# A change to a kernel

A Trainium2 kernel in raw Bass. Each change is traced through the code before it is run; then its result is given, and at the end why.

## The kernel

This version passes the check below. Parts that the changes do not touch are left out, as marked.

~~~python
from contextlib import ExitStack, contextmanager
import concourse.bass as bass
import numpy as np
from concourse import mybir
F32 = mybir.dt.float32
ACT = mybir.ActivationFunctionType
ALU = mybir.AluOpType
AX = mybir.AxisListType
P = 128
B = 2
T = 256
C = 256
# ... lines 13 to 17 left out
S = 4096
ST = S // P
E = 8
# ... lines 21 to 24 left out
def stage(nc, *names):
    with ExitStack() as es:
        sems = [es.enter_context(nc.semaphore(n)) for n in names]
        nums = [s.num for s in sems]
# ... lines 29 to 31 left out
class Steps:
    def __init__(self, engine, done):
        self.engine, self.done, self.n = engine, done, 0
    def __call__(self, instruction):
        self.n += 1
        instruction.then_inc(self.done, 1)
        self.engine.wait_ge(self.done, self.n)
# ... lines 39 to 73 left out
def normalize(nc, K, X, xn, xnT, eps, rms=False, w=None):
    with pool(nc, f"nrm{nc.next_id()}") as p:
# ... lines 76 to 80 left out
        shift = p.sb("shift", [P, NT])
        sq = p.sb("sq", [P, C])
        psT = p.ps("psT", [P, KC, 512])
        with stage(nc, "dve_step", "var_ready", "sd_ready", "rows_ready", "turned", "stored") as \
                (block, dve_step, var_ready, sd_ready, rows_ready, turned, stored):
            @block.vector
            def _(dve):
# ... lines 88 to 96 left out
                if rms:
                    step(nc.vector.tensor_tensor(shift[:], mv[:, :, 0], mv[:, :, 0], ALU.mult))
                    step(nc.vector.tensor_tensor(shift[:], shift[:], mv[:, :, 1], ALU.add))
                    nc.vector.tensor_scalar(var[:], shift[:], eps, None, ALU.add).then_inc(var_ready, 1)
# ... lines 101 to 127 left out
def gemms(nc, K, jobs, ring=4):
# ... lines 129 to 175 left out
def project_T(W, n_out, xT, evac, engine, cols=NTOK, kc=KC):
    return [(P, cols, [(W[:, k, m * P:(m + 1) * P], xT[:, k, 0:cols]) for k in range(kc)], evac(m), engine)
            for m in range(n_out // P)]
def project_rows(W, n_out, xT, evac, engine, bias=None, tiles=NT, kc=KC, ones=None):
# ... lines 180 to 191 left out
def store_parts(nc, K, jobs, SLOTS=6):
# ... lines 193 to 236 left out
                                            ALU.subtract).then_inc(third_ready, 1)
                for n, (m, w, _, bias, _) in enumerate(jobs):
                    dve.wait_ge(first_ready, n + 1)
                    if n >= 2:
                        dve.wait_ge(third_ready, n - 1)
                    dst, src, first = left[0:m, n % 2, 0:w], banks[0:m, n % RING, 0:w], parts[0:m, n % SLOTS, 0, 0:w]
                    if bias is None:
                        nc.vector.tensor_tensor(dst, src, first, ALU.subtract).then_inc(rest_ready, 1)
                    else:
                        nc.vector.scalar_tensor_tensor(out=dst, in0=src, scalar=bias, in1=first, op0=ALU.add, op1=ALU.subtract).then_inc(rest_ready, 1)
                    if n:
                        third(n - 1)
                third(len(jobs) - 1)
            @block.sync
            def _(sp):
                for n, (m, w, _, _, dst) in enumerate(jobs):
                    sp.wait_ge(third_ready, n + 1)
                    sp.dma_start(dst, parts[0:m, n % SLOTS, :, 0:w]).then_inc(stored[n % SLOTS], 16)
                for i in range(min(SLOTS, len(jobs))):
                    sp.wait_ge(stored[i], 16 * len(range(i, len(jobs), SLOTS)))
def key_pieces(dst, scratch, h, cols):
    return [(dst[i * D:(i + 1) * D], scratch[part, h * D:(h + 1) * D, cols]) for i, part in enumerate(K_PARTS)]
def stack_pieces(dst, scratch, parts, cols=slice(0, NTOK), c=0, chunks=1):
    return [(dst[i * D:(i + 1) * D], scratch[part, :, cols].rearrange("(h c d) n -> c d h n", c=chunks, d=D)[c])
            for i, part in enumerate(parts)]
class LongItem:
    heads = 1
    def __init__(self, n, key_tiles, q, k, v):
        self.n, self.key_tiles, self.q, self.k, self.v = n, key_tiles, q, k, v
        self.full = key_tiles // 8
        self.tail = key_tiles % 8
        self.units = -(-key_tiles // 4)
        self.parts = self.full + (1 if self.tail else 0)
    def maxima(self, s):
        if s < TB * self.full:
            t, c = s // self.full, s % self.full
            q = self.q[:, t * P:(t + 1) * P]
            mms = [(i * 512, q, self.k[:, c * 1024 + i * 512:c * 1024 + (i + 1) * 512]) for i in range(2)]
            return mms, (lambda ps: ps, lambda parts: parts[:, t, c:c + 1])
        w = self.tail * P
        mms = [(t * 512, self.q[:, t * P:(t + 1) * P], self.k[:, self.full * 1024:self.full * 1024 + w]) for t in range(TB)]
        return mms, (lambda ps: ps.rearrange("p (t n) -> p t n", t=TB)[:, :, 0:w], lambda parts: parts[:, :, self.full])
    def tiles(self, s):
        return range(4 * s, min(4 * s + 4, self.key_tiles))
    def scores(self, s):
        return [(i * T, self.k[:, kt * P:(kt + 1) * P], self.q) for i, kt in enumerate(self.tiles(s))]
    def values(self, s):
        return [(i * T, self.v(kt), kt % 4, kt < 4, kt >= self.key_tiles - 4) for i, kt in enumerate(self.tiles(s))]
    def combine(self):
        return [("comb", self.n % 4)]
def long_attention(nc, K, items, outs, scale, key_loads, next_loads, lead=2):
    N, n = len(items), items[0].units
    G = N * n
    COLS = items[0].heads * TB
    PARTS = items[0].parts
    GROUP = 4 // items[0].heads
    R = items[0].q.shape[0]
    SLOTS, NP, MR = 3, 3, 4
    ahead = n + lead
    order = [("max", a) for a in range(min(ahead, G))]
    for g in range(G):
        if g + ahead < G:
            order.append(("max", g + ahead))
        order.append(("score", g))
    place = {unit: i for i, unit in enumerate(order)}
    with pool(nc, f"sta{nc.next_id()}") as p:
        psS = p.ps("psS", [P, SLOTS, 1024])
        psO = p.ps("psO", [P, 2, T])
        psM = p.ps("psM", [P, 512])
        parts = p.sb("parts", [P, COLS, PARTS])
        neg = p.sb("neg", [P, COLS])
        rest = p.sb("rest", [P, COLS])
        split = p.sb("split", [P, MR, COLS, 3], BF16)
        probs = p.sb("probs", [P, NP, 1024])
        OT = p.sb("OT", [P, T])
        num = p.sb("num", [P, 2, T])
        den = p.sb("den", [P, 2, T])
        with stage(nc, "dve_step", "unit_ready", "max_taken", "max_split", "max_turned", "shifted", "probs_ready",
                   "probs_used", "o_copied", "combined", "n_copied", "sums_ready", "sums_read", "inverted", "out_ready",
                   "next_loaded", "keys0", "keys1", "keys2") as \
# ... lines 317 to 324 stand in the diff
                    if i >= 3:
                        sp.wait_ge(unit_ready, place["score", (i - 2) * n - 1] + 1)
                    for dst, src in key_loads(i):
                        sp.dma_start(dst, src).then_inc(keys[i % 3], 16)
                    if i == 2:
                        for dst, src in next_loads:
                            sp.dma_start(dst, src).then_inc(next_loaded, 16)
                sp.wait_ge(next_loaded, 16 * len(next_loads))
            @block.tensor
            def _(pe):
                def free_slot(at):
                    if at >= SLOTS:
                        kind, u = order[at - SLOTS]
                        pe.wait_ge(max_taken if kind == "max" else probs_ready, u + 1)
                def emit(kind, u):
                    at = place[kind, u]
                    free_slot(at)
                    item, s = items[u // n], u % n
                    mms = item.maxima(s)[0] if kind == "max" else item.scores(s)
                    for col, lhsT, rhs in mms:
                        last = nc.tensor.matmul(psS[:, at % SLOTS, col:col + rhs.shape[1]], lhsT, rhs, start=True, stop=True)
                    last.then_inc(unit_ready, 1)
                def maxima(u):
                    if u % n == 0:
                        i = u // n
                        pe.wait_ge(keys[i % 3], 16 * len(key_loads(i)) * (i // 3 + 1))
                    emit("max", u)
                def values(u):
                    pe.wait_ge(probs_ready, u + 1)
                    for col, v, group, first, final in items[u // n].values(u % n):
                        last = nc.tensor.matmul(psO[32 * group:32 * group + 32, 0, :], v, probs[:, u % NP, col:col + T],
                                                start=first, stop=final)
                    last.then_inc(probs_used, 1)
                def combine(h):
                    pe.wait_ge(o_copied, h + 1)
# ... lines 360 to 383 stand in the diff
                for g in range(G):
                    if g + ahead < G:
# ... lines 386 to 391 stand in the diff
                        if (g - 1) % n == 0 and h:
                            combine(h - 1)
                        values(g - 1)
                    if (g + 1) % n == 0 and (g + 1) // n < N:
# ... lines 396 to 401 stand in the diff
                def take(u):
                    at = place["max", u]
                    dve.wait_ge(unit_ready, at + 1)
                    item = items[u // n]
                    view, into = item.maxima(u % n)[1]
                    src = psS[:, at % SLOTS, :]
                    nc.vector.tensor_reduce(into(parts), view(src), AX.X, ALU.max).then_inc(max_taken, 1)
                    if (u + 1) % n == 0:
                        h = u // n
                        dve.wait_ge(max_taken, u + 1)
                        if h >= MR:
                            dve.wait_ge(max_turned, h - MR + 1)
                        m = split[:, h % MR, :, :]
                        step(nc.vector.tensor_reduce(neg[:], parts[:], AX.X, ALU.max, negate=True))
                        step(nc.vector.tensor_copy(m[:, :, 0], neg[:]))
                        step(nc.vector.tensor_tensor(rest[:], neg[:], m[:, :, 0], ALU.subtract))
                        step(nc.vector.tensor_copy(m[:, :, 1], rest[:]))
                        nc.vector.tensor_tensor(m[:, :, 2], rest[:], m[:, :, 1], ALU.subtract).then_inc(max_split, 1)
                def shift(h):
                    dve.wait_ge(max_turned, h + 1)
                    nc.vector.tensor_copy(items[h].q[SHIFT:SHIFT + 3, :], psM[SHIFT:SHIFT + 3, 0:COLS * P]).then_inc(shifted, 1)
                def invert(g):
                    dve.wait_ge(sums_read, g + 1)
                    nc.vector.reciprocal(den[:, g % 2, :], den[:, g % 2, :]).then_inc(inverted, 1)
                for u in range(min(ahead, G)):
                    take(u)
                shift(0)
                for g in range(G):
                    if g + ahead < G:
                        take(g + ahead)
                    if g > n and (g - 2) % n == 0 and (g - 2) // n % GROUP == 0:
                        invert((g - 2) // n // GROUP - 1)
                    if (g + 1) % n == 0 and (g + 1) // n < N:
                        shift((g + 1) // n)
                invert(N // GROUP - 1)
            @block.scalar
            def _(act):
                def copy_o(h):
                    act.wait_ge(probs_used, (h + 1) * n)
# ... lines 441 to 452 stand in the diff
                    h = (g - 1) // n
# ... lines 454 to 459 stand in the diff
                    act.wait_ge(unit_ready, place["score", g] + 1)
# ... lines 461 to 469 stand in the diff
                    gp.wait_ge(inverted, g + 1)
                    nc.gpsimd.tensor_tensor(outs[g], num[:, g % 2, :], den[:, g % 2, :], ALU.mult).then_inc(out_ready, 1)
                gp.wait_ge(out_ready, N // GROUP)
def short_attention(nc, K, q, k, values, outs, scale, mask, HP=2 * D):
    CHUNKS = HP // (2 * D)
    PAIRS = H // 2
    N = B * PAIRS
    GROUP = P // HP // 2
    SLOTS, NP, MR, LEAD = 3, 3, 4, 3
    order = [("max", u) for u in range(LEAD)]
    for u in range(N):
        if u + LEAD < N:
            order.append(("max", u + LEAD))
        order.append(("score", u))
    place = {unit: i for i, unit in enumerate(order)}
    heads = [[(u // PAIRS, u % PAIRS * 2 + j) for j in range(2)] for u in range(N)]
    def products(left, right, masks, u):
        out = []
        for j, (b, h) in enumerate(heads[u]):
            if mask:
                out.append((j * 512, K["ident16"], masks, True, False))
            for t in range(TB):
                for c in range(CHUNKS):
                    out.append((j * 512 + t * T, left(c, b, h)[:, t * P:(t + 1) * P], right(c, b, h), not mask and c == 0,
                                c == CHUNKS - 1 and (not mask or t == TB - 1)))
        return out
    with pool(nc, f"sht{nc.next_id()}") as p:
        psS = p.ps("psS", [P, SLOTS, 1024])
        psO = p.ps("psO", [P, 512])
        psM = p.ps("psM", [P, 512])
        neg = p.sb("neg", [P, 2 * TB])
        rest = p.sb("rest", [P, 2 * TB])
        split = p.sb("split", [P, MR, 2 * TB, 3], BF16)
        probs = p.sb("probs", [P, NP, 1024])
        num = p.sb("num", [P, 2, T])
        den = p.sb("den", [P, 2, T])
        with stage(nc, "dve_step", "unit_ready", "max_taken", "max_split", "max_turned", "shifted", "probs_ready",
                   "probs_used", "n_copied", "sums_ready", "sums_read", "inverted", "out_ready") as \
                (block, dve_step, unit_ready, max_taken, max_split, max_turned, shifted, probs_ready,
                 probs_used, n_copied, sums_ready, sums_read, inverted, out_ready):
            @block.tensor
            def _(pe):
                def emit(kind, u):
                    at = place[kind, u]
                    if at >= SLOTS:
                        before, v = order[at - SLOTS]
                        pe.wait_ge(max_taken if before == "max" else probs_ready, v + 1)
                    for col, lhsT, rhs, first, final in (products(q, k, K["mask16_q"], u) if kind == "max" else products(k, q, K["mask16_k"], u)):
                        last = nc.tensor.matmul(psS[:, at % SLOTS, col:col + rhs.shape[-1]], lhsT, rhs, start=first, stop=final)
                    last.then_inc(unit_ready, 1)
                def turn(u):
                    pe.wait_ge(max_split, u + 1)
                    if u:
                        pe.wait_ge(shifted, u)
                    if (u - 2) // GROUP > 0:
                        pe.wait_ge(sums_read, (u - 2) // GROUP)
                    for c in range(2 * TB):
                        last = nc.tensor.matmul(psM[SHIFT:SHIFT + 3, c * P:(c + 1) * P], split[:, u % MR, c, :], K["ident16"], start=True, stop=True)
                    last.then_inc(max_turned, 1)
                def values_product(u):
                    pe.wait_ge(probs_ready, u + 1)
                    if u % GROUP == 0 and u:
                        pe.wait_ge(n_copied, u // GROUP)
                    for kt in range(TB):
                        for j, (b, h) in enumerate(heads[u]):
                            row = HP * (h % (P // HP))
                            last = nc.tensor.matmul(psO[row:row + HP, 0:T], values(b, h, kt), probs[:, u % NP, j * 512 + kt * T:j * 512 + (kt + 1) * T],
                                                    start=kt == 0, stop=kt == TB - 1)
                    last.then_inc(probs_used, 1)
                def sums(g):
                    pe.wait_ge(n_copied, g + 1)
                    nc.tensor.matmul(psM[:, 0:T], K["sel"][HP], num[:, g % 2, :], start=True, stop=True).then_inc(sums_ready, 1)
                for u in range(LEAD):
                    emit("max", u)
                turn(0)
                for u in range(N):
# ... lines 546 to 554 stand in the diff
                        turn(u + 1)
                if (N - 1) % GROUP == 0:
                    sums((N - 1) // GROUP - 1)
                values_product(N - 1)
                sums(N // GROUP - 1)
            @block.vector
            def _(dve):
                step = Steps(dve, dve_step)
                def take(u):
                    dve.wait_ge(unit_ready, place["max", u] + 1)
                    nc.vector.tensor_reduce(neg[:], psS[:, place["max", u] % SLOTS, :].rearrange("p (i n) -> p i n", n=T),
                                            AX.X, ALU.max, negate=True).then_inc(max_taken, 1)
                    dve.wait_ge(max_taken, u + 1)
                    if u >= MR:
                        dve.wait_ge(max_turned, u - MR + 1)
                    m = split[:, u % MR, :, :]
                    step(nc.vector.tensor_copy(m[:, :, 0], neg[:]))
                    step(nc.vector.tensor_tensor(rest[:], neg[:], m[:, :, 0], ALU.subtract))
                    step(nc.vector.tensor_copy(m[:, :, 1], rest[:]))
                    nc.vector.tensor_tensor(m[:, :, 2], rest[:], m[:, :, 1], ALU.subtract).then_inc(max_split, 1)
                    dve.wait_ge(max_split, u + 1)
                def shift(u):
                    dve.wait_ge(max_turned, u + 1)
                    for j, (b, h) in enumerate(heads[u]):
                        last = nc.vector.tensor_copy(q(0, b, h)[SHIFT:SHIFT + 3, :], psM[SHIFT:SHIFT + 3, j * T:(j + 1) * T])
                    last.then_inc(shifted, 1)
                def invert(g):
                    dve.wait_ge(sums_read, g + 1)
                    nc.vector.reciprocal(den[:, g % 2, :], den[:, g % 2, :]).then_inc(inverted, 1)
                for u in range(LEAD):
                    take(u)
                shift(0)
                inverse = 0
                for u in range(N):
                    if u + LEAD < N:
                        take(u + LEAD)
                    if u >= 3 and (u - 2) % GROUP == 0:
                        invert((u - 2) // GROUP - 1)
                        inverse += 1
                    if u + 1 < N:
                        shift(u + 1)
                for g in range(inverse, N // GROUP):
                    invert(g)
            @block.scalar
            def _(act):
                def copy_numerators(g):
                    act.wait_ge(probs_used, (g + 1) * GROUP)
                    if g >= 2:
                        act.wait_ge(out_ready, g - 1)
                    nc.scalar.copy(num[:, g % 2, :], psO[:, 0:T]).then_inc(n_copied, 1)
                def copy_denominators(g):
                    act.wait_ge(sums_ready, g + 1)
                    nc.scalar.copy(den[:, g % 2, :], psM[:, 0:T]).then_inc(sums_read, 1)
                for u in range(N):
# ... lines 609 to 620 stand in the diff
                copy_numerators(N // GROUP - 1)
                copy_denominators(N // GROUP - 1)
            @block.gpsimd
            def _(gp):
                for g in range(N // GROUP):
                    gp.wait_ge(inverted, g + 1)
                    nc.gpsimd.tensor_tensor(outs(g), num[:, g % 2, :], den[:, g % 2, :], ALU.mult).then_inc(out_ready, 1)
                gp.wait_ge(out_ready, N // GROUP)
class Stacks:
    def __init__(self, nc, p, name, chunks=1, rows=PLAIN_ROWS):
        self.nc, self.chunks, self.rows = nc, chunks, rows
        self.scratch = [nc.dram_tensor(f"{name}_{n}_parts", (3, H * D * chunks, NTOK), BF16, kind="Internal").ap() for n in "qk"]
        self.tiles = [[p.sb(f"{n}S{c}", [rows if c == 0 else STACK, H, NTOK], BF16) for c in range(chunks)] for n in "qk"]
    def into(self, which, m):
        return self.scratch[which][:, m * P:(m + 1) * P, :].rearrange("s p n -> p s n")
    def load(self, K, tables=None):
        nc = self.nc
        qS, kS = self.tiles[0][0], self.tiles[1][0]
        pairs = [pair for which, parts in enumerate((Q_PARTS, K_PARTS)) for c in range(self.chunks)
                 for pair in stack_pieces(self.tiles[which][c], self.scratch[which], parts, c=c, chunks=self.chunks)]
        if tables is None:
            pairs += [(qS[SHIFT:], K["zeros_dram"].rearrange("s (h n) -> s h n", h=H)),
                      (kS[SHIFT:], K["ones_dram"].rearrange("s (h n) -> s h n", h=H))]
            load(nc, pairs)
        else:
            m = self.rows - SHIFT
            seqs = [slice(b * T, (b + 1) * T) for b in range(B)]
            load(nc, pairs,
                 [lambda s=s: nc.vector.tensor_copy(qS[SHIFT:, :, s], tables[SHIFT:self.rows, 0:H, :]) for s in seqs]
                 + [lambda s=s: nc.vector.tensor_copy(kS[SHIFT:, :, s], tables[SHIFT:self.rows, H:H + 1, :].to_broadcast([m, H, T])) for s in seqs])
    def attend(self, K, v, attT, scale, mask):
        HP = 2 * D * self.chunks
        per = P // HP
        groups = H // per
        short_attention(self.nc, K,
                        lambda c, b, h: self.tiles[0][c][:, h, b * T:(b + 1) * T], lambda c, b, h: self.tiles[1][c][:, h, b * T:(b + 1) * T],
                        lambda b, h, kt: v[:, b * TB + kt, h * HP:(h + 1) * HP],
                        lambda g: attT[:, g % groups, g // groups * T:(g // groups + 1) * T], scale, mask, HP)
class Weights:
    def __init__(self, nc, p, name, arrays, specs, also=(), vector=None, pool_engine=None):
        self.specs = specs[name]
        n = sum(int(np.prod(shape[1:])) for _, shape in self.specs.values())
        self.tile = p.sb("weights", [P, n])
        cut = [n * i // 4 for i in range(5)]
        load(nc, [(self.tile[:, a:b], arrays[name][:, a:b]) for a, b in zip(cut, cut[1:]) if b > a] + list(also), vector, pool_engine)
    def __getitem__(self, key):
        at, shape = self.specs[key]
        n = int(np.prod(shape[1:]))
        view = self.tile[0:shape[0], at:at + n]
        if len(shape) == 3:
            view = view.rearrange("p (k n) -> p k n", k=shape[1])
        return view
def add_to_residual(nc, K, X, W, attT, kc, bias):
    gemms(nc, K, project_rows(W, C, attT, lambda t: vadd(nc, X[:, t, :], X[:, t, :]), "v",
                           bias=bias, kc=kc, ones=K["ones"][0:1, :]))
def alibi_attention(nc, K, X, arrays, specs):
    with pool(nc, "l0a") as p:
        w = Weights(nc, p, "L0_attn", arrays, specs)
        xn = p.sb("xn", [P, NT, C])
        xnT = p.sb("xnT", [P, KC, NTOK])
        v = p.sb("v", [P, NT, 512])
        attT = p.sb("attT", [P, 4, NTOK])
        tables = p.sb("tables", [ALIBI_ROWS, H + 1, T])
        stacks = Stacks(nc, p, "L0_attn", rows=ALIBI_ROWS)
        load(nc, [(tables[SHIFT:], arrays["alibi"])])
        normalize(nc, K, X, xn, xnT, 1e-5)
        store_parts(nc, K, part_jobs(w["q"], C, xnT, w["bq"], stacks, 0) + part_jobs(w["k"], C, xnT, w["bk"], stacks, 1))
        gemms(nc, K, project_rows(w["v"], 512, xnT, lambda t: scopy(nc, v[:, t, :]), "s", bias=w["bv"], ones=K["ones"][0:1, :]))
        stacks.load(K, tables)
        stacks.attend(K, v, attT, 0.25, True)
        add_to_residual(nc, K, X, w["o"], attT, 4, w["bo"])
ALIBI_ROWS = PLAIN_ROWS + 6
def part_jobs(W, n_out, xT, bias, stacks, which, kc=KC, extra=None):
    return [(P, NTOK, [(W[:, k, m * P:(m + 1) * P], xT[:, k, :]) for k in range(kc)] + ([extra(m)] if extra else []),
             None if bias is None else bias[:, m:m + 1], stacks.into(which, m)) for m in range(n_out // P)]
def turn_all(K, rows, tiles, width, evac, engine):
    return [(P, P * min(4, tiles), [("turn", rows[:, t0 + t, k * P:(k + 1) * P], t * P) for t in range(min(4, tiles))],
             evac(k, t0), engine) for t0 in range(0, tiles, 4) for k in range(width // P)]
def cross_attention(nc, K, X, arrays, specs, name):
    raw = name == "L0_xattn"
# ... lines 701 to 977 left out
def hyperbolic_attention(nc, K, X, arrays, specs):
    NQ = 2 * H
    with pool(nc, "l1a") as p:
# ... lines 981 to 1078 left out
        with pool(nc, "l1c") as p1:
# ... lines 1080 to 1084 left out
            for b in range(B):
# ... lines 1086 to 1130 left out
                with stage(nc, "shifted", "exp_ready", "dve_step") as (block, shifted, exp_ready, dve_step):
                    @block.vector
                    def _(dve):
                        for i in range(4):
                            s = A[:, 4 * i:4 * i + 4, :].rearrange("p h (s n) -> p (h s) n", s=TB)
                            m = top[:, 4 * i:4 * i + 4, :].rearrange("p h s -> p (h s)").unsqueeze(2).to_broadcast([P, 4 * TB, T])
                            nc.vector.tensor_tensor(s, s, m, ALU.subtract).then_inc(shifted, 1)
# ... lines 1138 to 1148 left out
                    def _(act):
                        for i in range(4):
                            act.wait_ge(shifted, i + 1)
# ... lines 1152 to 1231 left out
def state_space(nc, K, X, arrays, specs):
    DI = 2 * C
    CH = DI // P
    NS = 16
    with pool(nc, "l2s") as p:
# ... lines 1237 to 1288 left out
        with pool(nc, "l2t") as p2:
# ... lines 1290 to 1296 left out
            with stage(nc, "spread", "input_ready", "decay_ready", "states_ready", "read_ready", "summed", "dve_step") as \
# ... lines 1298 to 1322 left out
                def _(dve):
                    N = NS * CH
# ... lines 1325 to 1331 left out
                    for i in range(N):
                        s, m = i // CH, i % CH
                        if i + 1 < N:
# ... lines 1335 to 1346 left out
                    dve.wait_ge(summed, N)
# ... lines 1348 to 1353 left out
def expert_choice(nc, K, X, arrays, specs):
    with pool(nc, "l2f") as p:
# ... lines 1356 to 1360 left out
        score = p.sb("score", [P, E, NT])
# ... lines 1362 to 1371 left out
        gemms(nc, K, project_rows(w["gate"], E, xnT, lambda t: (lambda ps, step: nc.scalar.activation(score[:, :, t], ps, ACT.Sigmoid)), "s"))
        gemms(nc, K, [(P, NTOK, [("turn", score[:, e, t:t + 1].to_broadcast([P, P]), t * P) for t in range(NT)], scopy(nc, scores[:, e, :]), "s")
                      for e in range(E)])
        with stage(nc, "dve_step", "counted") as (block, dve_step, counted):
            @block.vector
            def _(dve):
                step = Steps(dve, dve_step)
                for n in range(E * NT):
# ... lines 1380 to 1382 left out
                    nc.vector.tensor_scalar(junk[:, 0, :], scores[:, e, :], score[:, e, t:t + 1], 0.0, ALU.is_gt, ALU.add,
                                            accum_out=over[:, e, t:t + 1]).then_inc(counted, 1)
                    nc.vector.scalar_tensor_tensor(out=junk[:, 1, :], in0=scores[:, e, :], scalar=score[:, e, t:t + 1], in1=w["before"][:, t, :],
# ... lines 1386 to 1397 left out
        flat_score = score[:].rearrange("p e t -> p (e t)")
# ... lines 1399 to 1555 left out
def group_weights(nc, p, logit, gate):
# ... lines 1557 to 1560 left out
    with stage(nc, "dve_step", "shifted", "exp_ready") as (block, dve_step, shifted, exp_ready):
        @block.scalar
        def _(act):
            act.wait_ge(shifted, 2)
# ... lines 1565 to 1567 left out
        def _(dve):
# ... lines 1569 to 1577 left out
            V.tensor_tensor(gp[:], logit[:, :, 0:G], each(gmax[:], G), ALU.subtract).then_inc(shifted, 1)
            step(V.tensor_copy(ep[:], logit[:, :, G:G + E]))
            step(V.tensor_reduce(flat(emax), by_group(ep), AX.X, ALU.max))
            V.tensor_tensor(by_group(ep), by_group(ep), each(flat(emax), EG), ALU.subtract).then_inc(shifted, 1)
# ... lines 1582 to 1618 left out
def build(nc, x, out, arrays, specs, layers=None):
    with pool(nc, "top") as p:
        X = p.sb("X", [P, NT, C])
        const = Weights(nc, p, "consts", arrays, specs)
        K = {k: const[k] for k in specs["consts"]}
        K["sel"] = {32: K["sel32"], 64: K["sel64"]}
# ... lines 1625 to 1678 left out
def constants():
# ... lines 1680 to 1682 left out
    return {
        "ident": np.eye(P, dtype=np.float32),
        "sel32": (i[:, None] == i[None, :] // 32 * 32 + 16).astype(np.float32),
# ... lines 1686 to 1799 left out
        if layers is not None and name not in layers and name != "consts":
# ... lines 1801 to 1825 left out
~~~

## The check

Each version is built for the chip and then run in the instruction-level simulator with its race detector on. The run must end, and the outputs must be finite and agree with the reference within bounds. A version can fail by a data race, a semaphore race, a deadlock, NaN or inf, wrong values, a read of memory that it has not written, or a refusal by the build. The simulator fills memory that was never written with NaN and refuses most reads of bytes that still belong to an earlier tile. The race detector takes semaphore waits and drains, with what follows from them, as order. Queue order serves between TensorE's matmuls and transposes, except in the row-tile case below; on another engine it does not order a compute instruction's write after an earlier compute instruction's read, whatever the distance. It also counts as data races, when nothing orders them, two engines on one PSUM bank and 32-partition quadrant, reads included; two matmuls from different row tiles of one tiling mode into one bank and quadrant; and two Pool instructions in which different Q7 cores both read or both write the same 16 partitions, the cores being counted from each operand's start partition. A wait on an engine's compute instruction covers its earlier compute instructions. Most reads of SBUF or PSUM bytes last written under another tensor's name are refused, padding included.

## Change 1, to the kernel above

~~~diff
--- before.py
+++ after.py
@@ -317,8 +317,6 @@
                 (block, dve_step, unit_ready, max_taken, max_split, max_turned, shifted, probs_ready,
                  probs_used, o_copied, combined, n_copied, sums_ready, sums_read, inverted, out_ready,
                  next_loaded, *keys):
-            def group_of(h):
-                return h // GROUP
             @block.sync
             def _(sp):
                 for i in range(N):
@@ -360,24 +358,18 @@
                     for comb, row in items[h].combine():
                         last = nc.tensor.matmul(psO[32 * row:32 * row + 32, 1, :], K[comb], OT[:], start=True, stop=True)
                     last.then_inc(combined, 1)
-                    if (h + 1) % GROUP == 0:
-                        g = group_of(h)
-                        pe.wait_ge(n_copied, g + 1)
-                        pe.wait_ge(shifted, min(h + 2, N))
-                        nc.tensor.matmul(psM[:, 0:T], K["sel32"], num[:, g % 2, :], start=True, stop=True).then_inc(sums_ready, 1)
+                def sums(g):
+                    pe.wait_ge(n_copied, g + 1)
+                    nc.tensor.matmul(psM[:, 0:T], K["sel32"], num[:, g % 2, :], start=True, stop=True).then_inc(sums_ready, 1)
                 def turn(h):
                     pe.wait_ge(max_split, h + 1)
-                    done = group_count(h - 1)
-                    if done:
-                        pe.wait_ge(sums_read, done)
+                    if (h - 1) // GROUP > 0:
+                        pe.wait_ge(sums_read, (h - 1) // GROUP)
                     if h:
                         pe.wait_ge(shifted, h)
                     for c in range(COLS):
                         last = nc.tensor.matmul(psM[SHIFT:SHIFT + 3, c * P:(c + 1) * P], split[:, h % MR, c, :], K["ident16"], start=True, stop=True)
                     last.then_inc(max_turned, 1)
-                def group_count(h):
-                    last_combined = ((h + 1) * n - 2) // n - 1 if h >= 0 else -1
-                    return max(0, (last_combined + 1) // GROUP)
                 for u in range(min(ahead, G)):
                     maxima(u)
                 turn(0)
@@ -386,6 +378,8 @@
                         maxima(g + ahead)
                     if g % n == 0:
                         pe.wait_ge(shifted, g // n + 1)
+                    if g > n and (g - 2) % n == 0 and (g - 2) // n % GROUP == 0:
+                        sums((g - 2) // n // GROUP - 1)
                     emit("score", g)
                     if g >= 1:
                         h = (g - 1) // n
@@ -396,6 +390,7 @@
                         turn((g + 1) // n)
                 values(G - 1)
                 combine(N - 1)
+                sums(N // GROUP - 1)
             @block.vector
             def _(dve):
                 step = Steps(dve, dve_step)
@@ -441,12 +436,12 @@
                     if h:
                         act.wait_ge(combined, h)
                     nc.scalar.copy(OT[:], psO[:, 0, :]).then_inc(o_copied, 1)
-                def copy_sums(h):
-                    g = h // GROUP
-                    act.wait_ge(combined, h + 1)
+                def copy_numerators(g):
+                    act.wait_ge(combined, (g + 1) * GROUP)
                     if g >= 2:
                         act.wait_ge(out_ready, g - 1)
                     nc.scalar.copy(num[:, g % 2, :], psO[:, 1, :]).then_inc(n_copied, 1)
+                def copy_denominators(g):
                     act.wait_ge(sums_ready, g + 1)
                     nc.scalar.copy(den[:, g % 2, :], psM[:, 0:T]).then_inc(sums_read, 1)
                 for g in range(G):
@@ -454,6 +449,8 @@
                     ends = g >= 1 and (g - 1) % n == 0 and h
                     if ends:
                         copy_o(h - 1)
+                    if g > n and (g - 2) % n == 0 and (g - 2) // n % GROUP == 0:
+                        copy_denominators((g - 2) // n // GROUP - 1)
                     if g >= NP:
                         act.wait_ge(probs_used, g - NP + 1)
                     cols = T * len(items[g // n].values(g % n))
@@ -461,9 +458,10 @@
                     nc.scalar.activation(probs[:, g % NP, 0:cols], psS[:, place["score", g] % SLOTS, 0:cols],
                                          ACT.Exp, scale=scale).then_inc(probs_ready, 1)
                     if ends and h % GROUP == 0:
-                        copy_sums(h - 1)
+                        copy_numerators(h // GROUP - 1)
                 copy_o(N - 1)
-                copy_sums(N - 1)
+                copy_numerators(N // GROUP - 1)
+                copy_denominators(N // GROUP - 1)
             @block.gpsimd
             def _(gp):
                 for g in range(N // GROUP):
@@ -546,9 +544,9 @@
                     if u + LEAD < N:
                         emit("max", u + LEAD)
                     pe.wait_ge(shifted, u + 1)
-                    emit("score", u)
                     if u >= 2 and (u - 1) % GROUP == 0:
                         sums((u - 1) // GROUP - 1)
+                    emit("score", u)
                     if u:
                         values_product(u - 1)
                     if u + 1 < N:
@@ -609,12 +607,11 @@
                     ends = u >= 2 and (u - 1) % GROUP == 0
                     if ends:
                         copy_numerators((u - 1) // GROUP - 1)
+                        copy_denominators((u - 1) // GROUP - 1)
                     if u >= NP:
                         act.wait_ge(probs_used, u - NP + 1)
                     act.wait_ge(unit_ready, place["score", u] + 1)
                     nc.scalar.activation(probs[:, u % NP, :], psS[:, place["score", u] % SLOTS, :], ACT.Exp, scale=scale).then_inc(probs_ready, 1)
-                    if ends:
-                        copy_denominators((u - 1) // GROUP - 1)
                 if (N - 1) % GROUP == 0:
                     copy_numerators((N - 1) // GROUP - 1)
                     copy_denominators((N - 1) // GROUP - 1)
~~~

### Trace

1. Hunks in order, without judgement.
- 317: `group_of` is dropped.
- 360: `combine` loses its tail (wait `n_copied`, wait `shifted`, matmul into `psM`). A new `sums(g)` holds the matmul and only the `n_copied` wait. `turn` now waits `sums_read` for `(h - 1) // GROUP`, and `group_count` is gone.
- 386: PE calls `sums` one trip after the group's last `combine`, before `emit("score", g)`.
- 396: a final `sums(N // GROUP - 1)`.
- 441: `copy_sums` is split into `copy_numerators` (`psO` to `num`) and `copy_denominators` (`psM` to `den`).
- 454, 461: ACT calls them in trips g and g-1 of the same scheme, plus both at the end.
- 546: in `short_attention`, `sums` moves before the score.
- 609: in `short_attention`, `copy_denominators` moves before the exp.

2. Name check. `group_of` was used only in the removed tail and `group_count` only in `turn`, among the printed lines. Nothing printed still calls them, nor `copy_sums`.

3. Index range of the new condition `g > n and (g - 2) % n == 0 and (g - 2) // n % GROUP == 0`. With GROUP = 4 (`heads = 1`) and n = 8: g = 2 is stopped by `g > n`; g = 34 gives (32 // 8) = 4, so `sums(0)`; g = 66 gives `sums(1)`. With n = 2, g = 2 is stopped too and g = 10 gives `sums(0)`. The last group is never reached inside the loop, because g = N*n + 2 exceeds G, and is closed by the added call after `combine(N - 1)`. Each group is summed once, and DVE's `invert` uses the same condition.

4. Is `psM` safe against `shift`, now that `pe.wait_ge(shifted, min(h + 2, N))` is gone? Let J = (k+1)*GROUP. `sums(k)` is issued in trip Jn+2. For n >= 3 the last turn before it is turn(J), issued in trip Jn-1, and trip Jn ran `pe.wait_ge(shifted, g // n + 1)`, that is J+1. So DVE's read of turn(J) is finished. At the end, trip (N-1)n waited for shifted N. The replaced wait is thus covered.

5. Is the next turn held back until `den` has been copied? For n >= 3 turn(J+1) comes at trip (J+1)n-1 >= Jn+2, after `sums(k)`, and waits `sums_read` J // GROUP = k+1. For n = 8, GROUP = 4: turn(5) at g = 39 waits sums_read 1, and ACT's `copy_denominators(0)` belongs to trip 34. Ordered. For n = 2, however, turn(J+1) comes at Jn+1, before `sums(k)`, and would wait for ever. Whether any call has n = 2 (8 key tiles) is in lines left out; ST = 32 gives n = 8. This stays conditional.

6. Does the ACT/PE circle close at trip Jn+2 for n = 8? PE at g = 34: `maxima` needs at most `probs_ready` for score 32, then `sums(0)` waits n_copied 1. ACT in trip 33 ran `copy_o(3)`, exp(33), and then `copy_numerators(0)` waiting combined 4. Score 33 was emitted at PE trip 33 before `combine(3)`, and `combine(3)` waits o_copied 4, which ACT gives before exp(33). ACT trip 34 then waits sums_ready 1, issued by PE before score 34. No circle here. DVE's `invert(0)` at trip 34 follows its `take`, which needs only a maximum that PE emitted before `sums`.

7. Now `psO`: `psO = p.ps("psO", [P, 2, T])`. With T = 256 and 4-byte elements one partition holds 2*256*4 = 2048 bytes, which is one bank. `values` writes `psO[32 * group:32 * group + 32, 0, :]`, `combine` writes `psO[32 * row:..., 1, :]`, and `copy_numerators` reads `psO[:, 1, :]`: different columns, same bank, all four quadrants. The Trainium skill's PSUM page states that a TensorE write and a ScalarE read on one bank and quadrant collide even at disjoint columns.

8. What orders ACT's read before the next `values`? In the old code the tail of `combine` ran `pe.wait_ge(n_copied, g + 1)` before PE went on to `values(g - 1)` in the same trip. That wait is now only in `sums`, one trip later. Trip 33 on PE (n = 8, GROUP = 4, h = 4): `combine(3)` incs `combined` to 4; then `values(32)` waits only `probs_ready` 33, given by exp(32), and writes `psO[.., 0, :]` with groups 0 to 3. ACT in trip 33: exp(33), then `act.wait_ge(combined, 4)`, then `nc.scalar.copy(num[:, 0, :], psO[:, 1, :])`.

9. Is there an indirect order? For the read before the write, PE would need a wait on something ACT does after the copy; `values(32)` has only `probs_ready` 33, which precedes the copy in ACT's queue. For the write before the read, ACT would need `probs_used` 33; it has waited `probs_used` 33-3+1 = 31, i.e. `values(30)`, and `combined` 4, which precedes `values(32)` on PE. `unit_ready` for score 33 was raised before `combine(3)`. Neither direction is ordered: PE's writes for `values(32)` and ACT's copy can run together as soon as `combine(3)` ends.

10. Does `copy_o` have the same gap? It reads `psO[:, 0, :]` after `probs_used` h*n, and the next PE writes to that bank are `combine(h - 1)`, held by `pe.wait_ge(o_copied, h + 1)`, then `values`. That one is ordered.

11. Does the case arise? It needs `ends and h % GROUP == 0` inside the loop, so N > GROUP. N is set by calls in lines left out, but the double-buffered `num[:, g % 2, :]` and the `g >= 2` wait on `out_ready` are written for several groups. With N = GROUP only the final copy remains, after which PE writes nothing more to `psO`.

12. `short_attention`: `values_product` opens each group with `pe.wait_ge(n_copied, u // GROUP)`, so its `psO` read is held. With GROUP = 2, u = 3: ACT's `copy_numerators(0)` waits probs_used 2, raised by `values_product(1)` in PE trip 2; `sums(0)` then waits n_copied 1 and `copy_denominators(0)` sums_ready 1, before score 3 and exp 3. `turn(4)` waits sums_read (4-2)//2 = 1, after `sums(0)`. No circle, and `shifted` u+1 is waited just before `sums`.

13. Reuse of `num`: `copy_numerators(2)` waits out_ready 1, which follows inverted 1, sums_read 1 and so `sums(0)`'s read. Closed.

14. Weighing. The met fault is the `psO` bank: `values(Jn)` on PE against `copy_numerators` on ACT, unordered since the `n_copied` wait left `combine`. A deadlock would need n = 2, which nothing printed shows. The forecast is that the race detector reports a PSUM bank conflict in `long_attention`.

Verdict before the run: it fails with a data race (chance of passing: 6 in 100).

### Result

The version failed with a data race.

~~~text
PsumBankConflict: PSUM bank conflict (core 0): Activation READ(sta936_psO) and the earlier PE WRITE(sta936_psO) both use PSUM bank 6, partitions 0-31, and nothing orders them: the earlier instruction is PE instruction #481 and engine Activation is only synchronized with PE instructions through #480.
Prior Instruction I-1609 :  PE Matmult wait:S[probs_ready]>=37 out=[dt.float32@sta936_psO_set:[[512, 32], [1, 256]]] in=[dt.float32@sta936_probs_set:[[3072, 128], [1, 256]], dt.float32@L0_xattn_V_set+128:[[17408, 128], [1, 32]]] start_tensor_calc=True stop_tensor_calc=False tile_size=(128, 32) tile_position=(0, 0) 
Current Instruction I-3650 : ACT TensorCopy wait:S[combined]>=4 out=[dt.float32@sta936_num_set:[[512, 128], [1, 256]]] in=[dt.float32@sta936_psO_set+256:[[512, 128], [1, 256]]]  update:S[n_copied]++1
~~~

## Trying a fix

Steps 8 and 9 found this. `probs_ready` >= 37 marks `values(36)`, so n = 9 here and item 4 opens there; ACT's `combined` >= 4 copy is `copy_numerators(0)`. `values` must wait for `n_copied` at each new group, as `values_product` does, leaving the deferred `sums` alone.

~~~diff
--- before.py
+++ after.py
@@ -350,4 +350,6 @@
                 def values(u):
                     pe.wait_ge(probs_ready, u + 1)
+                    if u and u % (n * GROUP) == 0:
+                        pe.wait_ge(n_copied, u // (n * GROUP))
                     for col, v, group, first, final in items[u // n].values(u % n):
                         last = nc.tensor.matmul(psO[32 * group:32 * group + 32, 0, :], v, probs[:, u % NP, col:col + T],
~~~

At g = 37, PE runs `combine(3)`, then waits `n_copied` 1 before `values(36)`. ACT needs only score 37, issued earlier, and `combined` 4, so no circle forms; from the third group on, `out_ready` concerns an older group. `turn(5)` at g = 44 follows `sums(0)` at 38, and `short_attention` holds its own reads. The remaining risk is a call with n = 2, or a fault in omitted items that the first conflict hid. Chance of passing: 90 in 100.

The patched version passed the check.

The run confirms that the wait before `values(36)` orders the pair, and that the checked calls end; the patched version was not run on a chip. It is a cure, and the deferred `sums` stays. The overlap that it removes of a new group's first `values` with `copy_numerators` is the conflict itself. For n = 2, `turn` would still come before the `sums` it awaits, so another mend would be needed there.

## Why change 1 failed

The skill's PSUM page gives the deciding rule: a PE write and an ACT read on one bank and quadrant must be ordered, even at disjoint columns. Before the change the tail of `combine` ran `pe.wait_ge(n_copied, g + 1)` ahead of the next `values`.

A chip would be exposed too: the PSUM page measured a `PSUM_COLLISION` error and wrong read data for such pairs when they overlap. This kernel's overlap on a chip is not run.

The trace in hindsight. Step 9 decided it, on steps 7 and 8. Two counts slipped without effect. Step 9 gave ACT's last `probs_used` wait as 31, yet `copy_o(3)` in the same trip waits for 32, that is `values(31)`, still before `values(32)`. In step 10 the wait of `combine(h - 1)` comes to `o_copied` h, not h + 1. The worked case n = 8 was an assumption from ST = 32; with n = 9 the trips are 37 and 38 instead of 33 and 34, in the same order of events.

Step 11's doubt is settled: `values(36)` belongs to item 4, so N is at least 5. The n = 2 deadlock of step 5 rested on left-out calls. The patched version keeps that order of `turn` and `sums` and ends, so the checked calls do not meet it. Step 12 took GROUP = 2 although D is not printed.

To carry over. When a wait moves to a later function together with the instruction it seemed to serve, list every instruction of that engine between the old place and the new one, and check whether any of them relied on the wait: whether it, or an instruction of another engine that waits for its increment, touches bytes that the awaited instruction or any other that the wait covers reads or writes, with at least one of the two writing, or touches the same PSUM bank and 32-partition quadrant at all, other columns included. Such an instruction needs the wait or another order in its place.
